# A change to a kernel

A Trainium2 kernel in Tile. Each change is traced through the code before it is run; then its result is given, and at the end why.

## The inputs

From the reference program:

~~~python
kernel_name = 'mk_gnn_preln_d1_gnn_r8_ca77dd'
_drawn_inputs = setup_inputs
def setup_inputs(seed: int=0):
    np.random.seed(seed)
    _w = jnp.asarray
    def _rec_inputs():
        import jax
        import jax.numpy as jnp
        _gk = jax.random.key(seed)
        x = -0.000202 + 1 * jax.random.normal(jax.random.fold_in(_gk, 1), (6250, 128), jnp.float32)
        src = jax.random.randint(jax.random.fold_in(_gk, 2), (200000,), 0, 6250, jnp.int32)
        dst = jnp.minimum((6250 * jax.random.uniform(jax.random.fold_in(_gk, 3), (200000,)) ** 2.0).astype(jnp.int32), 49999)
        _o = jnp.argsort(dst, stable=True)
        src = src[_o]
        dst = dst[_o]
        edge_attr_20 = jax.random.uniform(jax.random.fold_in(_gk, 11), (200000, 20), jnp.float32, 0.0, 1)
        edge_weight1 = jax.random.uniform(jax.random.fold_in(_gk, 13), (200000, 1), jnp.float32, 0.0, 1)
        return (x, src, dst, edge_attr_20, edge_weight1)
    x, src, dst, edge_attr_20, edge_weight1 = _rec_inputs()
    def _L0_gnn_setup():
        import jax, jax.numpy as jnp
        import numpy as np
        N_ATOMS = 6250
        N_PAIRS = 200000
        F = 128
        NF = 128
        RBF = 20
        LOG2 = float(np.log(2.0))
        def shifted_softplus(x):
            return jax.nn.softplus(x) - LOG2
        key = jax.random.key(seed)
        ks = jax.random.split(key, 12)
        inv = lambda n: 1.0 / np.sqrt(n)
        return {'atomic_embedding': jax.random.normal(ks[0], (N_ATOMS, F), jnp.float32), 'pair_indices': jax.random.randint(ks[1], (2, N_PAIRS), 0, N_ATOMS, jnp.int32), 'f_ij': jax.random.uniform(ks[2], (N_PAIRS, RBF), jnp.float32), 'f_ij_cutoff': jax.random.uniform(ks[3], (N_PAIRS, 1), jnp.float32), 'W_in': jax.random.normal(ks[4], (F, NF), jnp.float32) * inv(F), 'W_f1': jax.random.normal(ks[5], (RBF, NF), jnp.float32) * inv(RBF), 'b_f1': jnp.zeros((NF,), jnp.float32), 'W_f2': jax.random.normal(ks[6], (NF, NF), jnp.float32) * inv(NF), 'b_f2': jnp.zeros((NF,), jnp.float32), 'W_o1': jax.random.normal(ks[7], (NF, F), jnp.float32) * inv(NF), 'b_o1': jnp.zeros((F,), jnp.float32), 'W_o2': jax.random.normal(ks[8], (F, F), jnp.float32) * inv(F), 'b_o2': jnp.zeros((F,), jnp.float32)}
    _L0_gnn_all = _L0_gnn_setup()
    _L0_gnn_in = {k: v for k, v in _L0_gnn_all.items() if k in ('W_in', 'W_f1', 'b_f1', 'W_f2', 'b_f2', 'W_o1', 'b_o1', 'W_o2', 'b_o2')}
    del _L0_gnn_all
    return {'x': x, 'src': src, 'dst': dst, 'edge_attr_20': edge_attr_20, 'edge_weight1': edge_weight1, 'L0_gnn_W_in': _L0_gnn_in['W_in'], 'L0_gnn_W_f1': _L0_gnn_in['W_f1'], 'L0_gnn_b_f1': _L0_gnn_in['b_f1'], 'L0_gnn_W_f2': _L0_gnn_in['W_f2'], 'L0_gnn_b_f2': _L0_gnn_in['b_f2'], 'L0_gnn_W_o1': _L0_gnn_in['W_o1'], 'L0_gnn_b_o1': _L0_gnn_in['b_o1'], 'L0_gnn_W_o2': _L0_gnn_in['W_o2'], 'L0_gnn_b_o2': _L0_gnn_in['b_o2']}
def setup_inputs(seed=0):
    import zlib
    import numpy as np
    out = dict(_drawn_inputs(seed))
    spreads = {'L0_gnn_b_f1': (0.0, 0.1),
     'L0_gnn_b_f2': (0.0, 0.1),
     'L0_gnn_b_o1': (0.0, 0.1),
     'L0_gnn_b_o2': (0.0, 0.1)}
    factors = {}
    for name, (base, spread) in spreads.items():
        noise = np.random.default_rng([zlib.crc32(name.encode()), seed]).standard_normal(out[name].shape)
        drawn = base * np.exp(spread * noise) if base else spread * noise
        out[name] = jnp.asarray(drawn.astype(out[name].dtype))
    for name, factor in factors.items():
        out[name] = (out[name] * factor).astype(out[name].dtype)
    return out
~~~

## The kernel

This version passes the check below.

~~~python
from contextlib import ExitStack
import concourse.bass as bass
import concourse.tile as tile
from concourse import mybir
from concourse._compat import with_exitstack
F32 = mybir.dt.float32
BF16 = mybir.dt.bfloat16
I32 = mybir.dt.int32
I16 = mybir.dt.int16
F16 = mybir.dt.float16
AF = mybir.ActivationFunctionType
ALU = mybir.AluOpType
AX = mybir.AxisListType
PSUM = bass.MemoryType.PSUM
DRAM = bass.MemoryType.DRAM
SP = mybir.EngineType.SP
EPS = 1e-5
P = 128
SC = 1024
SEG = 512
SLOW = (2, 2, 2, 2)
FAST = (3, 3, 2)
HALF_RATE = (2, 2)
FIRST = ([1, 3], [5, 7])
PREP_GAP = 9
TAIL_AHEAD = 5
FLAG_AT = 40
WIN = 42
NR = 3 * WIN
NACC = 4
EARLY_N = 256
@with_exitstack
def tile_gnn(ctx: ExitStack, tc: tile.TileContext, x, fB, cT, srcT, srcr, dstr, win_, wf1, wf2, bias, bo1c, wo1,
             wo2, consts, ident, out, n_edges):
    nc = tc.nc
    N = out.shape[0]
    NP = x.shape[0]
    NB, RB, BE = fB.shape
    EP = NB * BE
    KF = 6 * RB
    K1 = KF + 3
    FE = RB * BE // P
    NSC = EP // SC
    HALF = NSC // 2
    NCH = -(-n_edges // P)
    NQ = -(-NCH // 4)
    NPT = NP // P
    groups = node_groups(NP)
    tgroups = [(g * 512, min(4, (NP - g * 512) // P)) for g in range(-(-NP // 512))]
    NG = len(groups)
    caps = base_caps(NP, NSC)
    ACC_R = NP + P
    ZR = 10 if ACC_R % 10 == 0 else 1
    K1_END, K2_END, K3_END = 2, 8, 140
    Z2, Z3 = [0,0,1,1,2,2,3,3,4,4], [12+3*j for j in range(10)]
    CE = min(128, EP // P)
    spread = big(NSC)
    rounds, dense_units = dense_plan(NQ, NP, prep_start(NG)) if spread else ([], {})
    dense_slot = {q: (k, j) for k, qs in enumerate(rounds) for j, q in enumerate(qs)}
    order = {}
    for q in range(NQ):
        if q not in dense_slot:
            for c in range(min(4, NCH - 4 * q)):
                order[4 * q + c] = len(order)
    RET = max(120, len(order) - 64)
    cp = ctx.enter_context(tc.tile_pool(name="cp", bufs=1))
    dp = ctx.enter_context(tc.tile_pool(name="dp", bufs=1, space=DRAM))
    edge = ctx.enter_context(ExitStack())
    ld = edge.enter_context(tc.tile_pool(name="ld", bufs=3))
    wk = edge.enter_context(tc.tile_pool(name="wk", bufs=2))
    sp_ = edge.enter_context(tc.tile_pool(name="sp", bufs=4))
    ps = edge.enter_context(tc.tile_pool(name="ps", bufs=2, space=PSUM))
    accs = []
    for k in range(NACC):
        a_ = dp.tile([ACC_R, P], F32, name=f"acc{k}")
        accs.append(a_)
    tab = dp.tile([NP * 3, P], BF16, name="tab")
    reld = dp.tile([NSC, SC], BF16, name="reld")
    src16 = dp.tile([NSC, SC], I16, name="src16")
    fsd = dp.tile([NB, 6, RB * BE], BF16, name="fsd")
    con = cp.tile([P, 16], F32, name="con")
    loads = {}
    st = {}
    fst = {}
    idt = cp.tile([P, P], F32, name="idt")
    x_sb = cp.tile([P, NPT, P], F32, name="x_sb")
    win_sb = cp.tile([P, P], F32, name="win_sb")
    w1f = cp.tile([K1, P], F32, name="w1f")
    w2 = cp.tile([P, P], F32, name="w2")
    bf = cp.tile([3, P], F32, name="bf")
    bo2b = cp.tile([P, P], F32, name="bo2b")
    bo1_sb = cp.tile([P, 1], F32, name="bo1_sb")
    nbo1 = cp.tile([P, 1], F32, name="nbo1")
    srcT_sb = cp.tile([P, EP // P], I32, name="srcT_sb")
    cT_sb = cp.tile([P, EP // P], F32, name="cT_sb")
    wo1_sb = cp.tile([P, P], F32, name="wo1_sb")
    wo2_sb = cp.tile([P, P], F32, name="wo2_sb")
    accT = cp.tile([P, NP], F32, name="accT")
    zero = accT[:, :ACC_R // ZR] if ZR > 1 else cp.tile([P, ACC_R], F32, name="zero")
    iot = cp.tile([P, 512], F16, name="iot")
    rowid = con[:, 0:1]
    wgt = con[:, 1:2]
    wgt2 = con[:, 2:3]
    trash = con[:, 3:4]
    half = con[:, 4:5]
    def zero_piece(eng, k, j, parts=1):
        v = accs[k].rearrange("(p t) f -> p (t f)", p=P).rearrange("p (r e) -> r p e", r=ZR)
        w = ACC_R // ZR // parts
        for h in range(parts):
            eng.dma_start(v[j][:, h * w:(h + 1) * w], zero[:, :w])
    def xt_load(g):
        o, T = groups[g]
        nc.sync.dma_start(x_sb[:, o // P:o // P + T], x[o:o + T * P, :].rearrange("(t p) f -> p t f", p=P))
    pst = {}
    def prep_stat(g):
        o, T = groups[g]
        bn = wk.tile([P, 4, 6], F32, tag="bn", name="bn", bufs=1)
        mv = wk.tile([P, 4, 2], F32, tag="mv", name="mv", bufs=1)
        for t in range(T):
            nc.vector.bn_stats(bn[:, t], x_sb[:, o // P + t])
        for t in range(T):
            nc.vector.bn_aggr(mv[:, t], bn[:, t])
        var = wk.tile([P, 4], F32, tag="var", name="var", bufs=1)
        nc.vector.tensor_scalar(var[:, :T], mv[:, :T, 1], EPS, None, op0=ALU.add)
        pst[g] = {"mv": mv, "var": var}
    def prep_rs0(g):
        T = groups[g][1]
        r0 = wk.tile([P, 4], F32, tag="r0", name="r0", bufs=1)
        nc.scalar.activation(r0[:, :T], pst[g]["var"][:, :T], AF.Ln)
        nc.scalar.activation(r0[:, :T], r0[:, :T], AF.Exp, scale=-0.5)
        pst[g]["r0"] = r0
    def prep_norm(g):
        o, T = groups[g]
        rs = wk.tile([P, 4], F32, tag="rs", name="rs", bufs=1)
        r0 = pst[g]["r0"]
        nc.vector.tensor_tensor(rs[:, :T], r0[:, :T], r0[:, :T], op=ALU.mult)
        nc.vector.tensor_tensor(rs[:, :T], rs[:, :T], pst[g]["var"][:, :T], op=ALU.mult)
        nc.vector.tensor_scalar(rs[:, :T], rs[:, :T], -0.5, 1.5, op0=ALU.mult, op1=ALU.add)
        nc.vector.tensor_tensor(rs[:, :T], rs[:, :T], r0[:, :T], op=ALU.mult)
        xn = wk.tile([P, 4, P], F32, tag="rm", name="xn", bufs=1)
        for t in range(T):
            nc.vector.tensor_scalar(xn[:, t], x_sb[:, o // P + t], pst[g]["mv"][:, t, 0:1], rs[:, t:t + 1],
                                    op0=ALU.subtract, op1=ALU.mult)
        pst[g]["xn"] = xn
    def prep_tp(g):
        T = groups[g][1]
        hps = ps.tile([P, 4, P], F32, tag="W", name="hps")
        for t in range(T):
            nc.tensor.transpose(hps[:, t, :], pst[g]["xn"][:, t, :], idt)
        pst[g]["hps"] = hps
    def prep_relu(g):
        T = groups[g][1]
        h = wk.tile([P, 4, P], F32, tag="h", name="h", bufs=1)
        nc.scalar.activation(h[:, :T], pst[g]["hps"][:, :T], AF.Relu)
        pst[g]["h"] = h
    def prep_mm(g):
        T = groups[g][1]
        xps = ps.tile([P, 4, P], F32, tag="W", name="xps")
        for t in range(T):
            nc.tensor.matmul(xps[:, t, :], pst[g]["h"][:, t, :], win_sb, start=True, stop=True)
        pst[g]["xs"] = xps
    def prep_x1(g):
        T = groups[g][1]
        x3 = wk.tile([P, 4, 3, P], BF16, tag="x3", name="x3", bufs=1)
        nc.scalar.copy(x3[:, :T, 0], pst[g]["xs"][:, :T])
        pst[g]["x3"] = x3
    def prep_rm(g):
        T = groups[g][1]
        rm = wk.tile([P, 4, P], F32, tag="rm", name="rm", bufs=1)
        nc.vector.tensor_tensor(rm[:, :T], pst[g]["xs"][:, :T], pst[g]["x3"][:, :T, 0], op=ALU.subtract)
        pst[g]["rm"] = rm
    def prep_x2(g):
        T = groups[g][1]
        nc.scalar.copy(pst[g]["x3"][:, :T, 1], pst[g]["rm"][:, :T])
    def prep_x3(g):
        o, T = groups[g]
        w = T * P
        x3 = pst[g]["x3"]
        nc.vector.tensor_tensor(x3[:, :T, 2], pst[g]["rm"][:, :T], x3[:, :T, 1], op=ALU.subtract)
        tab_write(g)
    def tab_write(g):
        o, T = groups[g]
        nc.sync.dma_start(tab[o * 3:(o + T * P) * 3, :].rearrange("(t p k) f -> p t k f", t=T, k=3),
                          pst[g]["x3"][:, :T])
        del pst[g]
    def fb_load(b):
        t_ = ld.tile([P, FE], F32, tag="fb", name="fb", bufs=2)
        nc.sync.dma_start(t_, fB[b].rearrange("r e -> (r e)").rearrange("(p e) -> p e", p=P))
        fst[b] = {"f": t_}
    def fb_1(b):
        f3 = wk.tile([P, 3, FE], BF16, tag="f3", name="f3", bufs=2)
        nc.scalar.copy(f3[:, 0], fst[b]["f"])
        fst[b]["f3"] = f3
    def fb_2(b):
        fr = wk.tile([P, FE], F32, tag="fr", name="fr", bufs=1)
        nc.vector.tensor_tensor(fr, fst[b]["f"], fst[b]["f3"][:, 0], op=ALU.subtract)
        fst[b]["fr"] = fr
    def fb_3(b):
        nc.scalar.copy(fst[b]["f3"][:, 1], fst[b]["fr"])
    def fb_4(b):
        f3 = fst[b]["f3"]
        nc.vector.tensor_tensor(f3[:, 2], fst[b]["fr"], f3[:, 1], op=ALU.subtract)
        v = fsd[b].rearrange("g (p e) -> p g e", p=P)
        nc.sync.dma_start(v[:, 0:3], f3[:, 0:1].to_broadcast([P, 3, FE]))
        nc.sync.dma_start(v[:, 3:5], f3[:, 1:2].to_broadcast([P, 2, FE]))
        nc.sync.dma_start(v[:, 5:6], f3[:, 2:3])
        del fst[b]
    def load_sc(s):
        n = min(SC, NQ * SEG - s * SC)
        pp, hh, nh = s % HALF, s // HALF, n // SEG
        top = caps[s]
        ft = fts[s % len(fts)]
        b, o = s * SC // BE, s * SC % BE
        nc.sync.dma_start(ft[:KF, :n], fsd[b].rearrange("g (r e) -> (g r) e", r=RB)[:, o:o + n])
        sb = ld.tile([P, SC], I16, tag="sb", name="sb")
        nc.sync.dma_start(sb[:, :n], src16[s:s + 1, :n].to_broadcast([P, n]))
        rb = ld.tile([NR, SC], BF16, tag="rb", name="rb")
        nc.sync.dma_start(rb[:, :n], reld[s:s + 1, :n].to_broadcast([NR, n]))
        wn = ld.tile([NR, 2, P], BF16, tag="wn", name="wn")
        _, regs = nc.values_load_multi_w_load_instructions(
            base_i[pp:pp + 1, hh, 0:nh], engines=[SP], min_val=0, max_val=top,
            skip_runtime_bounds_check_because="clamped on the chip to [0, top]")
        for j in range(nh):
            nc.sync.dma_start(wn[:, j, :], tab[bass.ds(regs[j] * 3, NR), :])
        loads[s] = (ft, sb, rb, wn)
    def s1_pe(q):
        ft = loads[q // 2][0]
        j = q % 2
        z = ps.tile([P, 512], F32, tag="z", name="z")
        nc.tensor.matmul(z, ws, ft[:K1, j * SEG:(j + 1) * SEG], start=True, stop=True)
        st[q] = {"z": z}
    def s1_exp(q):
        e = wk.tile([P, 512], F32, tag="e", name="e")
        nc.scalar.activation(e, st[q]["z"], AF.Abs)
        nc.scalar.activation(e, e, AF.Exp, scale=-1.0)
        st[q]["e"] = e
    def s1_ln(q):
        l = wk.tile([P, 512], F32, tag="l", name="l")
        nc.scalar.activation(l, st[q]["e"], AF.Ln, bias=half, scale=0.5)
        st[q]["l"] = l
    def s1_oh(q):
        rb = loads[q // 2][2]
        j = q % 2
        oh = wk.tile([NR, 512], BF16, tag="oh", name="oh")
        nc.vector.tensor_scalar(oh, rb[:, j * SEG:(j + 1) * SEG], rowid[:NR], None, op0=ALU.is_equal)
        st[q]["oh"] = oh
    def s1_eq(q):
        if q in dense_slot:
            return
        sb = loads[q // 2][1]
        j = q % 2
        eq = wk.tile([P, 4, P], F32, tag="eq", name="eq", bufs=3)
        nc.vector.tensor_tensor(eq, sb[:, j * SEG:(j + 1) * SEG].rearrange("p (c i) -> p c i", c=4),
                                srcT_sb[:, q * 4:q * 4 + 4].unsqueeze(2).to_broadcast([P, 4, P]), op=ALU.is_equal)
        st[q]["eq"] = eq
    def s1_guard(q):
        a = wk.tile([P, 512], F32, tag="a", name="a")
        nc.vector.scalar_tensor_tensor(a, st[q]["z"], 0.0, st[q]["l"], op0=ALU.max, op1=ALU.add)
        st[q]["a"] = a
    def nchunks(q):
        return min(4, NCH - 4 * q)
    def s2_pe_x(q):
        wn = loads[q // 2][3]
        j = q % 2
        xg = ps.tile([P, 4, P], F32, tag="xg", name="xg", bufs=1)
        for c in range(4):
            nc.tensor.matmul(xg[:, c, :], st[q]["oh"][:, c * P:(c + 1) * P], wn[:, j, :], start=True, stop=True)
        st[q]["xg"] = xg
    def s2_pe_w(q):
        W = ps.tile([P, 4, P], F32, tag="W", name="W")
        nc.tensor.matmul(W.rearrange("p c f -> p (c f)"), ones3[:, :P], b2rep.rearrange("k c f -> k (c f)"),
                         start=True, stop=False)
        for c in range(4):
            nc.tensor.matmul(W[:, c, :], st[q]["a"][:, c * P:(c + 1) * P], w2, start=False, stop=(c == 3))
        st[q]["W"] = W
    def s2_copy(q):
        xc = wk.tile([P, 4, P], F32, tag="xc", name="xc")
        for c in range(4):
            nc.scalar.mul(xc[:, c, :], st[q]["xg"][:, c, :], cT_sb[:, 4 * q + c:4 * q + c + 1])
        st[q]["xc"] = xc
    def s2_m(q):
        m = ms[q % 3]
        nc.vector.tensor_tensor(m[:, :, :P], st[q]["W"], st[q]["xc"], op=ALU.mult)
        st[q]["m"] = m
    def s3_pe(q):
        if q in dense_slot:
            return
        m = st[q]["m"]
        st[q]["p"] = []
        for h in range(2):
            pp = ps.tile([P, 2, 256], F32, tag="P", name="pp")
            for c in range(2):
                k = 2 * h + c
                nc.tensor.matmul(pp[:, c, :129], st[q]["eq"][:, k, :], m[:, k, :129], start=True, stop=True)
            st[q]["p"].append(pp)
    def s3_copy(q, h):
        if q in dense_slot:
            if h == 0:
                s4_part(q, 0)
            return
        if h == 0:
            st[q]["s"] = sp_.tile([P, 4, 132], F32, tag="s", name="s")
        nc.scalar.copy(st[q]["s"][:, 2 * h:2 * h + 2, :129], st[q]["p"][h][:, :, :129])
    def s3_idx(q):
        if q in dense_slot:
            s4_rem(q, 1)
            return
        s = st[q]["s"]
        jf = sp_.tile([P, 4], F32, tag="jf", name="jf")
        if late.get("jg") != q // 8:
            late["jg"] = q // 8
            late["jd"] = sp_.tile([P, 32], F32, tag="jd", name="jd", bufs=2)
            q8 = q // 8 * 32
            n8 = min(32, EP // P - q8)
            nc.vector.tensor_scalar(late["jd"][:, :n8], srcT_sb[:, q8:q8 + n8], trash, None, op0=ALU.subtract)
        jd = late["jd"][:, 4 * (q % 8):4 * (q % 8) + 4]
        ji = sp_.tile([P, 4], I32, tag="ji", name="ji")
        nc.vector.scalar_tensor_tensor(jf, s[:, :, 128], wgt2, jd, op0=ALU.is_lt, op1=ALU.mult)
        nc.vector.tensor_scalar(ji, jf, trash, None, op0=ALU.add)
        st[q]["ji"] = ji
    def acc_of(k):
        if k < K1_END:
            return 0
        if k < K2_END:
            return k % 2
        if k < K3_END:
            return k % 3
        if k < RET:
            return k % 4
        return 1 + k % 3
    def s4_part(q, k):
        r_, j = dense_slot[q]
        if j == 0 and k == 0:
            parts[r_] = wk.tile([P, 8, 3, P], BF16, tag="parts", name="parts")
            sfs[r_] = wk.tile([P, 8], F32, tag="sf", name="sf")
        src_ = st[q]["m"][:, :, :P] if k == 0 else st[q]["rem"]
        nc.scalar.copy(parts[r_][:, 4 * j:4 * j + 4, k], src_)
    def s4_rem(q, k):
        r_, j = dense_slot[q]
        pt = parts[r_][:, 4 * j:4 * j + 4]
        if k == 1:
            rem = wk.tile([P, 4, P], F32, tag="rem", name="rem", bufs=1)
            nc.vector.tensor_tensor(rem, st[q]["m"][:, :, :P], pt[:, :, 0], op=ALU.subtract)
            nc.vector.tensor_copy(sfs[r_][:, 4 * j:4 * j + 4], srcT_sb[:, 4 * q:4 * q + 4])
            st[q]["rem"] = rem
        else:
            nc.vector.tensor_tensor(pt[:, :, 2], st[q]["rem"], pt[:, :, 1], op=ALU.subtract)
            del st[q]
    def unit_oh(u):
        r_, b, d = u
        w = min(512, NP - b * 512)
        oh = wk.tile([P, 512], BF16, tag="doh", name="doh", bufs=6)
        nc.vector.tensor_scalar(oh[:, :w], iot[:, :w], float(512 * b), sfs[r_][:, d:d + 1], op0=ALU.add,
                                op1=ALU.is_equal)
        dst_[u] = oh
    def unit_mm(u):
        r_, b, d = u
        w = min(512, NP - b * 512)
        if d == 0:
            dst_["dn"] = ps.tile([P, 512], F32, tag="dn", name="dn", bufs=1)
        oh = dst_.pop(u)
        for k in range(3):
            nc.tensor.matmul(dst_["dn"][:, :w], parts[r_][:, d, k], oh[:, :w], start=(d == 0 and k == 0),
                             stop=(d == 4 * len(rounds[r_]) - 1 and k == 2))
    def unit_evac(r_, b):
        w = min(512, NP - b * 512)
        v = accT[:, b * 512:b * 512 + w]
        if r_ == 0:
            nc.vector.tensor_copy(v, dst_.pop("dn")[:, :w])
        else:
            nc.vector.tensor_tensor(v, dst_.pop("dn")[:, :w], v, op=ALU.add)
    parts, sfs, dst_ = {}, {}, {}
    def s3_scatter(q):
        if q in dense_slot:
            return
        for c in range(nchunks(q)):
            nc.gpsimd.indirect_dma_start(
                out=accs[acc_of(order[4 * q + c])][:, :],
                out_offset=bass.IndirectOffsetOnAxis(ap=st[q]["ji"][:, c:c + 1], axis=0), in_=st[q]["s"][:, c, :P],
                in_offset=None, compute_op=ALU.add)
        del st[q]
    idx = {}
    late = {}
    def load_idx(s):
        dst_sb = wk.tile([HALF, SC], I32, tag="idx", name="dst_sb", bufs=2)
        nc.sync.dma_start(dst_sb, dstr[s * HALF:(s + 1) * HALF])
        src_i = wk.tile([HALF, SC], I32, tag="idx", name="src_i", bufs=2)
        nc.sync.dma_start(src_i, srcr[s * HALF:(s + 1) * HALF])
        idx[s] = (dst_sb, src_i)
    def src_cast(s, eng):
        s16 = wk.tile([HALF, SC], I16, tag="s16", name="s16", bufs=1)
        eng.tensor_copy(s16, idx[s][1])
        nc.sync.dma_start(src16[s * HALF:(s + 1) * HALF, :], s16)
    with tc.manual_schedule():
        nc.scalar.preload_act_table_set("natural_log_exp_and_others")
        nc.gpsimd.memset(zero, 0.0)
        for j in range(ZR * 4 // 10):
            zero_piece(nc.gpsimd, 0, j)
        fts = []
        for i in range(3):
            ft_ = cp.tile([P, SC], BF16, name=f"ft{i}")
            fts.append(ft_)
            nc.gpsimd.memset(ft_[96:P, :], 1.0)
        nc.gpsimd.iota(iot, pattern=[[1, 512]], base=0, channel_multiplier=0, allow_small_or_imprecise_dtypes=True)
        xt_load(0)
        nc.scalar.dma_start(con, consts)
        fb_load(0)
        nc.scalar.dma_start(idt, ident)
        load_idx(0)
        nc.sync.dma_start(win_sb, win_)
        nc.sync.dma_start(w1f, wf1)
        nc.sync.dma_start(srcT_sb[:, :CE], srcT[:, :CE])
        nc.sync.dma_start(w2, wf2)
        nc.sync.dma_start(bf, bias[0:1, :].to_broadcast([3, P]))
        nc.sync.dma_start(cT_sb[:, :CE], cT[:, :CE])
        base_i = cp.tile([HALF, 2, 2], I32, name="base_i")
        ext = cp.tile([HALF, 4], F32, name="ext")
        onesc = cp.tile([P, 1], F32, name="onesc")
        ones3 = cp.tile([3, 512], BF16, name="ones3")
        nc.vector.memset(onesc, 1.0)
        def split3(dst, src, rows, c0, tag):
            p = cp.tile([rows, 3, P], BF16, name=f"{tag}_parts")
            r = cp.tile([rows, P], F32, name=f"{tag}_rem")
            nc.vector.tensor_copy(p[:, 0], src)
            nc.vector.tensor_tensor(r, src, p[:, 0], op=ALU.subtract)
            nc.vector.tensor_copy(p[:, 1], r)
            nc.vector.tensor_tensor(p[:, 2], r, p[:, 1], op=ALU.subtract)
            nc.vector.tensor_scalar(dst, p[:, 0], con[:rows, c0:c0 + 1], None, op0=ALU.mult)
            for k in range(1, 3):
                nc.vector.scalar_tensor_tensor(dst, p[:, k], con[:rows, c0 + k:c0 + k + 1], dst, op0=ALU.mult,
                                               op1=ALU.add)
        def rel(s):
            dst_sb = idx[s][0]
            nc.vector.tensor_scalar(base_i[:, s, :], dst_sb[:, ::SEG], con[:HALF, 5 + s:6 + s], 0.0, op0=ALU.min,
                                    op1=ALU.max)
            rel_f = wk.tile([HALF, SC], F32, tag="rel_f", name="rel_f", bufs=1)
            nc.vector.tensor_tensor(
                rel_f.rearrange("p (h e) -> p h e", h=2), dst_sb.rearrange("p (h e) -> p h e", h=2),
                base_i[:, s, :].unsqueeze(2).to_broadcast([HALF, 2, SEG]), op=ALU.subtract)
            rel_b = wk.tile([HALF, SC], BF16, tag="rel_b", name="rel_b", bufs=1)
            nc.vector.tensor_scalar(rel_b, rel_f, 255.0, None, op0=ALU.min)
            nc.sync.dma_start(reld[s * HALF:(s + 1) * HALF, :], rel_b)
            return rel_f
        def rel_ext(s, rel_f):
            nc.vector.tensor_reduce(ext[:, s:s + 1], rel_f, axis=AX.X, op=ALU.max)
            nc.vector.tensor_reduce(ext[:, 2 + s:3 + s], rel_f, axis=AX.X, op=ALU.min)
        prep_stat(0)
        prep_rs0(0)
        fb_1(0)
        prep_norm(0)
        prep_tp(0)
        fb_2(0)
        prep_relu(0)
        prep_mm(0)
        fb_3(0)
        fb_4(0)
        rel0 = rel(0)
        prep_x1(0)
        prep_rm(0)
        prep_x2(0)
        prep_x3(0)
        src_cast(0, nc.gpsimd)
        ws = cp.tile([K1, P], BF16, name="ws")
        split3(ws, w1f, K1, 7, "w1")
        load_sc(0)
        nc.vector.memset(ones3, 1.0)
        b2p = cp.tile([3, P], BF16, name="b2p")
        split3(b2p, bf, 3, 10, "b2")
        b2rep = cp.tile([3, 4, P], BF16, name="b2rep")
        nc.gpsimd.tensor_copy(b2rep, b2p.unsqueeze(1).to_broadcast([3, 4, P]))
        for j in range(ZR * 4 // 10, ZR):
            zero_piece(nc.gpsimd, 0, j)
        ms = []
        for i in range(3):
            m_ = cp.tile([P, 4, 132], F32, name=f"m{i}")
            nc.vector.tensor_copy(m_[:, :, 128:129], wgt.unsqueeze(1).to_broadcast([P, 4, 1]))
            ms.append(m_)
        if NQ > 2:
            load_sc(1)
        if NB > 1:
            fb_load(1)
        for j in range(ZR):
            zero_piece(nc.sync, 1, j)
        hooks = {}
        def at(i, point, fn, *a):
            hooks.setdefault((i, point), []).append((fn, a))
        def run(i, point):
            for fn, a in hooks.pop((i, point), []):
                fn(*a)
        def late_cols():
            nc.sync.dma_start(srcT_sb[:, CE:], srcT[:, CE:])
            nc.sync.dma_start(cT_sb[:, CE:], cT[:, CE:])
        if spread:
            at(3, "D2", rel_ext, 0, rel0)
        else:
            rel_ext(0, rel0)
        if CE < EP // P:
            at(20, "L", late_cols)
        def second_half():
            r = rel(1)
            src_cast(1, nc.vector)
            rel_ext(1, r)
        if spread:
            at(12, "L", load_idx, 1)
            at(14, "D2", second_half)
        else:
            load_idx(1)
            second_half()
        for j in range(ZR):
            at(Z2[j] if spread else 0, "L", zero_piece, nc.sync, 2, j)
        for j in range(ZR):
            at(Z3[j] if spread else 0, "L", zero_piece, nc.sync, 3, j)
        for g in range(1, NG):
            if not spread:
                xt_load(g)
                for fn in (prep_stat, prep_rs0, prep_norm, prep_tp, prep_relu, prep_mm, prep_x1, prep_rm, prep_x2,
                           prep_x3):
                    fn(g)
                continue
            t0 = prep_start(g)
            at(t0 - 3, "L", xt_load, g)
            at(t0 - 1, "D2", prep_stat, g)
            at(t0, "A1", prep_rs0, g)
            at(t0, "D2", prep_norm, g)
            at(t0 + 1, "PE2", prep_tp, g)
            at(t0 + 2, "A1", prep_relu, g)
            at(t0 + 2, "PE2", prep_mm, g)
            at(t0 + 3, "A1", prep_x1, g)
            at(t0 + 3, "D1", prep_rm, g)
            at(t0 + 3, "A2", prep_x2, g)
            at(t0 + 3, "D2", prep_x3, g)
        for b in range(1, NB):
            t0 = 2 if b == 1 else 8 * b - 8
            if b > 1:
                at(max(0, t0 - 3), "L", fb_load, b)
            at(t0, "A1", fb_1, b)
            at(t0, "D2", fb_2, b)
            at(t0 + 1, "A1", fb_3, b)
            at(t0 + 1, "D2", fb_4, b)
        mid = NQ // 2 if spread else 0
        def late_loads():
            nc.sync.dma_start(bo2b, bias[1:2, :].to_broadcast([P, P]))
            nc.sync.dma_start(bo1_sb, bo1c)
            nc.sync.dma_start(wo1_sb, wo1)
            nc.sync.dma_start(wo2_sb, wo2)
        def late_bias():
            nc.vector.tensor_scalar(nbo1, bo1_sb, -1.0, None, op0=ALU.mult)
            bb = wk.tile([P, 4, P], F32, tag="rm", name="bb", bufs=1)
            nc.vector.tensor_copy(bb[:, 0], bo1_sb.to_broadcast([P, P]))
            bps = ps.tile([P, 4, P], F32, tag="W", name="bps")
            nc.tensor.matmul(bps[:, 0], bb[:, 0], wo2_sb, start=True, stop=True)
            nc.vector.tensor_tensor(bo2b, bo2b, bps[:, 0], op=ALU.add)
        def r0_load(g):
            o, T = tgroups[g]
            t_ = ld.tile([P, 4, P], F32, tag="f3", name="r0t", bufs=2)
            nc.sync.dma_start(t_[:, :T], accs[0][o:o + T * P, :].rearrange("(t p) f -> p t f", p=P))
            pst["r", g] = t_
        def r0_tp(g):
            T = tgroups[g][1]
            tp = ps.tile([P, 4, P], F32, tag="dn", name="rtp", bufs=1)
            for t in range(T):
                nc.tensor.transpose(tp[:, t, :], pst["r", g][:, t, :], idt)
            pst["p", g] = tp
        def r0_add(g):
            o, T = tgroups[g]
            v = accT[:, o:o + T * P]
            u = pst["p", g].rearrange("p t f -> p (t f)")[:, :T * P]
            if rounds:
                nc.vector.tensor_tensor(v, u, v, op=ALU.add)
            else:
                nc.vector.tensor_copy(v, u)
        def x_bias(t):
            n = min(4, NPT - t)
            v = x_sb[:, t:t + n]
            nc.vector.tensor_tensor(v, v, bo2b.unsqueeze(1).to_broadcast([P, n, P]),
                                    op=ALU.add)
        at(mid, "L", late_loads)
        at(mid + 2 if spread else 0, "D2", late_bias)
        for t in range(0, NPT, 4):
            i = mid + 8 * (t // 4) if spread else 0
            at(min(i + 4, NQ + 1), "D2", x_bias, t)
        for g in range(len(tgroups)):
            i = NQ - (len(order) - RET) // 4 + 3 + g if spread else NQ + 2
            at(min(i, NQ + 2), "L", r0_load, g)
            at(min(i + 2, NQ + 3), "PE2", r0_tp, g)
            at(min(i + 3, NQ + 4), "D1", r0_add, g)
        for q in dense_slot:
            at(q + 3, "A1", s4_part, q, 1)
            at(q + 3, "D1", s4_rem, q, 2)
        for i, us in dense_units.items():
            for u in us:
                at(i - 1, "D1", unit_oh, u)
                at(i, "PE2", unit_mm, u)
                if u[2] == 4 * len(rounds[u[0]]) - 1:
                    at(i + 1, "D0", unit_evac, u[0], u[1])
        flagf = cp.tile([HALF, 4], F32, name="flagf")
        flag1 = cp.tile([1, 1], F32, name="flag1")
        flagi = cp.tile([1, 1], I32, name="flagi")
        def flag_pe():
            nc.vector.tensor_scalar(flagf[:, 0:2], ext[:, 0:2], float(WIN), None, op0=ALU.is_ge)
            nc.vector.tensor_scalar(flagf[:, 2:4], ext[:, 2:4], 0.0, None, op0=ALU.is_lt)
            late["fps"] = ps.tile([P, 4], F32, tag="W", name="fps")
            nc.tensor.matmul(late["fps"][:1, :], onesc[:HALF], flagf, start=True, stop=True)
        def flag_dve():
            nc.vector.tensor_reduce(flag1, late["fps"][:1, :], axis=AX.X, op=ALU.max)
            nc.vector.tensor_scalar(flagi, flag1, 0.0, float(NCH), op0=ALU.is_gt, op1=ALU.mult)
        at(FLAG_AT if spread else NQ + 3, "PE2", flag_pe)
        at(FLAG_AT + 1 if spread else NQ + 4, "D1", flag_dve)
        cut = NQ - 8 if spread else NQ + 5
        def iteration(i):
            if i % 2 == 0 and i // 2 + 2 <= (NQ - 1) // 2:
                load_sc(i // 2 + 2)
            run(i, "L")
            run(i, "D0")
            if i < NQ:
                s1_pe(i)
                s1_exp(i)
                s1_ln(i)
                s1_oh(i)
                s1_eq(i)
            run(i, "A1")
            run(i, "D1")
            if 0 <= i - 1 < NQ:
                s2_pe_x(i - 1)
                s2_pe_w(i - 1)
                s2_copy(i - 1)
            if i < NQ:
                s1_guard(i)
            if 0 <= i - 1 < NQ:
                s2_m(i - 1)
            if 0 <= i - 2 < NQ:
                s3_pe(i - 2)
                s3_copy(i - 2, 0)
                s3_copy(i - 2, 1)
            run(i, "PE2")
            run(i, "A2")
            if 0 <= i - 2 < NQ:
                s3_idx(i - 2)
            run(i, "D2")
            if 0 <= i - 2 < NQ:
                s3_scatter(i - 2)
        for i in range(cut):
            iteration(i)
    trips = nc.values_load(flagi, min_val=0, max_val=NCH, skip_runtime_bounds_check_because="0 or the number of chunks")
    with tc.For_i(0, trips, 1) as ci:
        dcol = wk.tile([P, 1], I32, bufs=1, tag="dcol", name="dcol")
        nc.sync.dma_start(dcol, dstr.rearrange("s (e o) -> (s e) o", o=1)[bass.ds(ci * P, P), :])
        rcol = wk.tile([P, 1], BF16, bufs=1, tag="rcol", name="rcol")
        nc.sync.dma_start(rcol, reld.rearrange("s (e o) -> (s e) o", o=1)[bass.ds(ci * P, P), :])
        scol = wk.tile([P, 1], I32, bufs=1, tag="scol", name="scol")
        nc.sync.dma_start(scol, srcr.rearrange("s (e o) -> (s e) o", o=1)[bass.ds(ci * P, P), :])
        ccol = wk.tile([P, 1], F32, bufs=1, tag="ccol", name="ccol")
        nc.sync.dma_start(ccol, cT[:, bass.ds(ci, 1)])
        sb = wk.tile([P, P], I32, bufs=1, tag="fsb", name="fsb")
        nc.sync.dma_start(sb, srcr.rearrange("s e -> (s e)")[bass.ds(ci * P, P)].unsqueeze(0).to_broadcast([P, P]))
        ft = wk.tile([P, P], BF16, bufs=1, tag="fft", name="fft")
        nc.vector.memset(ft[96:P, :], 1.0)
        fsel = fsd.rearrange("b g (r e) -> b (g r) e", r=RB)
        nc.sync.dma_start(ft[:KF, :], fsel[bass.ds(ci // (BE // P), 1), :, bass.ds((ci % (BE // P)) * P, P)]
                          .rearrange("o m e -> (o m) e"))
        x3 = wk.tile([P, 3, P], BF16, bufs=1, tag="fx3", name="fx3")
        nc.gpsimd.indirect_dma_start(out=x3.rearrange("p k f -> p (k f)"), out_offset=None,
                                     in_=tab.rearrange("(n k) f -> n (k f)", k=3),
                                     in_offset=bass.IndirectOffsetOnAxis(ap=dcol[:, 0:1], axis=0))
        ok = wk.tile([P, 4], F32, bufs=1, tag="ok", name="ok")
        nc.vector.tensor_scalar(ok[:, 0:1], rcol, float(WIN), None, op0=ALU.is_ge)
        nc.vector.tensor_scalar(ok[:, 1:2], rcol, 0.0, None, op0=ALU.is_lt)
        nc.vector.tensor_tensor(ok[:, 2:3], ok[:, 0:1], ok[:, 1:2], op=ALU.add)
        nc.vector.tensor_tensor(ok[:, 3:4], ok[:, 2:3], ccol, op=ALU.mult)
        xw = wk.tile([P, P], F32, bufs=1, tag="fxw", name="fxw")
        nc.vector.tensor_tensor(xw, x3[:, 0], x3[:, 1], op=ALU.add)
        nc.vector.tensor_tensor(xw, xw, x3[:, 2], op=ALU.add)
        z = ps.tile([P, P], F32, tag="z", name="fz")
        nc.tensor.matmul(z, ws, ft[:K1, :], start=True, stop=True)
        e = wk.tile([P, P], F32, bufs=1, tag="fe", name="fe")
        nc.scalar.activation(e, z, AF.Abs)
        nc.scalar.activation(e, e, AF.Exp, scale=-1.0)
        nc.scalar.activation(e, e, AF.Ln, bias=half, scale=0.5)
        a = wk.tile([P, P], F32, bufs=1, tag="fa", name="fa")
        nc.vector.scalar_tensor_tensor(a, z, 0.0, e, op0=ALU.max, op1=ALU.add)
        W = ps.tile([P, P], F32, tag="W", name="fW")
        nc.tensor.matmul(W, ones3[:, :P], b2rep[:, 0, :], start=True, stop=False)
        nc.tensor.matmul(W, a, w2, start=False, stop=True)
        m = wk.tile([P, 132], F32, bufs=1, tag="fm", name="fm")
        nc.vector.tensor_copy(m[:, 128:129], wgt)
        nc.vector.scalar_tensor_tensor(m[:, :P], W, ok[:, 3:4], xw, op0=ALU.mult, op1=ALU.mult)
        eq = wk.tile([P, P], F32, bufs=1, tag="feq", name="feq")
        nc.vector.tensor_tensor(eq, sb, scol.to_broadcast([P, P]), op=ALU.is_equal)
        pp = ps.tile([P, 132], F32, tag="P", name="fpp")
        nc.tensor.matmul(pp[:, :129], eq, m[:, :129], start=True, stop=True)
        s = wk.tile([P, P], F32, bufs=1, tag="fs", name="fs")
        nc.scalar.copy(s, pp[:, :P])
        dlt = wk.tile([P, 2], F32, bufs=1, tag="dlt", name="dlt")
        nc.vector.tensor_scalar(dlt[:, 0:1], scol, trash, None, op0=ALU.subtract)
        nc.vector.scalar_tensor_tensor(dlt[:, 1:2], pp[:, 128:129], wgt2, dlt[:, 0:1], op0=ALU.is_lt, op1=ALU.mult)
        ji = wk.tile([P, 1], I32, bufs=1, tag="fji", name="fji")
        nc.vector.tensor_scalar(ji, dlt[:, 1:2], trash, None, op0=ALU.add)
        nc.gpsimd.indirect_dma_start(out=accs[1][:, :], out_offset=bass.IndirectOffsetOnAxis(ap=ji[:, 0:1], axis=0),
                                     in_=s, in_offset=None, compute_op=ALU.add)
    with tc.manual_schedule():
        for i in range(cut, NQ + 5):
            iteration(i)
        assert not hooks, hooks.keys()
    edge.close()
    la = ctx.enter_context(tc.tile_pool(name="la", bufs=TAIL_AHEAD + 2))
    tk = ctx.enter_context(tc.tile_pool(name="tk", bufs=3))
    pt = ctx.enter_context(tc.tile_pool(name="pt", bufs=2, space=PSUM))
    with tc.manual_schedule():
        tl = {}
        TG = len(tgroups)
        def t_load(g, k):
            o, T = tgroups[g]
            t_ = la.tile([P, 4, P], F32, tag=f"a{k}", name="ta_in")
            nc.sync.dma_start(t_[:, :T], accs[k][o:o + T * P, :].rearrange("(t p) f -> p t f", p=P))
            tl.setdefault(g, {})[k] = t_
        def t_sum1(g):
            T = tgroups[g][1]
            a2 = tl[g][2]
            nc.gpsimd.tensor_tensor(a2[:, :T], a2[:, :T], tl[g][3][:, :T], op=ALU.add)
        def t_sum2(g):
            T = tgroups[g][1]
            a1 = tl[g][1]
            eng = nc.vector if g % 2 else nc.gpsimd
            eng.tensor_tensor(a1[:, :T], a1[:, :T], tl[g][2][:, :T], op=ALU.add)
        def t_tp(g):
            tp = pt.tile([P, 4, P], F32, tag="tp", name="tp")
            for t in range(tgroups[g][1]):
                nc.tensor.transpose(tp[:, t, :], tl[g][1][:, t, :], idt)
            tl[g]["tp"] = tp
        def t_cp(g):
            o, w = tgroups[g][0], tgroups[g][1] * P
            oT = tk.tile([P, 512], F32, tag="oT", name="oT")
            nc.vector.tensor_tensor(oT[:, :w], tl[g]["tp"].rearrange("p t f -> p (t f)")[:, :w], accT[:, o:o + w],
                                    op=ALU.add)
            tl[g]["oT"] = oT
        def t_z(g):
            w = tgroups[g][1] * P
            z = pt.tile([P, 512], F32, tag="z", name="tz", bufs=4)
            nc.tensor.matmul(z[:, :w], wo1_sb, tl[g]["oT"][:, :w], start=True, stop=True)
            tl[g]["z"] = z
        def t_ln(g):
            w = tgroups[g][1] * P
            z = tl[g]["z"]
            e = tk.tile([P, 512], F32, tag="e", name="te")
            nc.scalar.activation(e[:, :w], z[:, :w], AF.Abs, bias=bo1_sb)
            nc.scalar.activation(e[:, :w], e[:, :w], AF.Exp, scale=-1.0)
            l = tk.tile([P, 512], F32, tag="l", name="tl")
            nc.scalar.activation(l[:, :w], e[:, :w], AF.Ln, bias=half, scale=0.5)
            tl[g]["l"] = l
        def t_act(g):
            w = tgroups[g][1] * P
            a = tk.tile([P, 512], F32, tag="a", name="ta")
            nc.vector.scalar_tensor_tensor(a[:, :w], tl[g]["z"][:, :w], nbo1, tl[g]["l"][:, :w], op0=ALU.max,
                                           op1=ALU.add)
            tl[g]["act"] = a
        def t_y(g):
            y = pt.tile([P, 4, P], F32, tag="y", name="ty")
            for t in range(tgroups[g][1]):
                nc.tensor.matmul(y[:, t, :], tl[g]["act"][:, t * P:(t + 1) * P], wo2_sb, start=True, stop=True)
            tl[g]["y"] = y
        def t_out(g):
            o, T = tgroups[g]
            w = T * P
            y = tk.tile([P, 4, P], F32, tag="yo", name="yo")
            nc.vector.tensor_tensor(y[:, :T], tl[g]["y"][:, :T], x_sb[:, o // P:o // P + T, :], op=ALU.add)
            full = min(T, max(0, (N - o) // P))
            if full:
                nc.sync.dma_start(out[o:o + full * P, :].rearrange("(t p) f -> p t f", p=P), y[:, :full])
            rest = min(N - o, w) - full * P
            if rest > 0:
                nc.sync.dma_start(out[o + full * P:o + full * P + rest, :], y[:rest, full, :])
            del tl[g]
        ends = [1 + (len(order) + j) % 3 for j in range(3)]
        for g in range(0, min(TAIL_AHEAD, TG), 2):
            for k in ends:
                for h in range(g, min(g + 2, TAIL_AHEAD, TG)):
                    t_load(h, k)
        for j in range(-1, TG + 4):
            if TAIL_AHEAD <= j + TAIL_AHEAD < TG:
                for k in (1, 2, 3):
                    t_load(j + TAIL_AHEAD, k)
            if j + 1 < TG:
                t_sum1(j + 1)
                t_sum2(j + 1)
            if 0 <= j < TG:
                t_tp(j)
            if 0 <= j - 1 < TG:
                t_cp(j - 1)
                t_z(j - 1)
            if 0 <= j - 3 < TG:
                t_act(j - 3)
                t_y(j - 3)
            if 0 <= j - 1 < TG:
                t_ln(j - 1)
            if 0 <= j - 4 < TG:
                t_out(j - 4)
def dense_plan(nq, n, busy):
    nb = -(-n // 512)
    rounds, units = [], {}
    i, prev = 8, 0
    while True:
        for size in (2, 1):
            r, t, plan = len(rounds), i, []
            for b in range(nb):
                d = 0
                for k in (SLOW if t < busy or b % 2 else FAST) if size == 2 else HALF_RATE:
                    plan += [(t, (r, (b + 2) % nb, d + j)) for j in range(k)]
                    d += k
                    t += 1
            if t <= nq - 13:
                break
        else:
            return rounds, units
        rounds.append((FIRST[r] if r < 2 else [prev + 8, prev + 24])[:size])
        for j, u in plan:
            units.setdefault(j, []).append(u)
        prev, i = i, t
def node_groups(n):
    first = min(EARLY_N, n)
    return [(0, first // P)] + [(o, min(2, (n - o) // P)) for o in range(first, n, 256)]
def big(n_sc):
    return n_sc >= 64
def prep_start(g):
    return 6 + PREP_GAP * (g - 1)
def base_caps(n, n_sc):
    groups = node_groups(n)
    caps = []
    for s in range(n_sc):
        ready = n
        if big(n_sc) or s < 2:
            for g in range(1, len(groups)):
                if prep_start(g) + 3 >= 2 * s - 4:
                    ready = groups[g][0]
                    break
        caps.append(ready - WIN)
    return caps
def _layout(inputs):
    import numpy as np
    p = "L0_gnn_"
    x = np.asarray(inputs["x"])
    src, dst = np.asarray(inputs["src"]), np.asarray(inputs["dst"])
    f, c = np.asarray(inputs["edge_attr_20"]), np.asarray(inputs["edge_weight1"])
    n, e = x.shape[0], src.shape[0]
    rb = f.shape[1]
    be = 4 * SC
    np_ = -(-n // P) * P
    ep = -(-e // be) * be
    pad = ep - e
    xp = np.pad(x, ((0, np_ - n), (0, 0)))
    fp = np.pad(f, ((0, pad), (0, 0)))
    srcp = np.pad(src, (0, pad))
    dstp = np.pad(dst, (0, pad), mode="edge")
    n_sc = ep // SC
    caps = np.array(base_caps(np_, n_sc), np.float32)
    lane = np.arange(P)
    con = np.zeros((P, 16), np.float32)
    con[:, 0] = lane // 3
    con[:, 1] = np.power(3.0, 63.0 - lane)
    con[:, 2] = 2.0 * con[:, 1]
    con[:, 3] = np_ + lane
    con[:, 4] = 0.5
    con[:n_sc // 2, 5] = caps[:n_sc // 2]
    con[:n_sc // 2, 6] = caps[n_sc // 2:]
    part = np.array([0, 1, 2, 0, 1, 0])
    for r in range(6 * rb + 3):
        con[r, 7 + (part[r // rb] if r < 6 * rb else r - 6 * rb)] = 1.0
    for r in range(3):
        con[r, 10 + r] = 1.0
    idt = np.eye(P).astype(np.float32)
    wf1, bf1 = np.asarray(inputs[p + "W_f1"]), np.asarray(inputs[p + "b_f1"])
    return {
        "x": xp,
        "fB": fp.reshape(-1, be, rb).transpose(0, 2, 1),
        "cT": np.pad(c[:, 0], (0, pad)).reshape(-1, P).T,
        "srcT": srcp.reshape(-1, P).T,
        "srcr": srcp.reshape(-1, SC),
        "dstr": dstp.reshape(-1, SC),
        "win": np.asarray(inputs[p + "W_in"]),
        "wf1": np.concatenate([wf1] * 6 + [bf1[None]] * 3, 0),
        "wf2": np.asarray(inputs[p + "W_f2"]),
        "bias": np.stack([np.asarray(inputs[p + "b_f2"]), np.asarray(inputs[p + "b_o2"])]),
        "bo1": np.asarray(inputs[p + "b_o1"]).reshape(-1, 1),
        "wo1": np.asarray(inputs[p + "W_o1"]),
        "wo2": np.asarray(inputs[p + "W_o2"]),
        "consts": con,
        "ident": idt,
    }
def kernel(**inputs):
    import numpy as np
    import concourse.bacc as bacc
    from concourse.bass_utils import run_bass_kernel_spmd
    n_nodes, n_edges = inputs["x"].shape[0], inputs["src"].shape[0]
    nc = bacc.Bacc("TRN2", target_bir_lowering=False, num_devices=1)
    arrays, args = {}, []
    for name, a in _layout(inputs).items():
        a = np.ascontiguousarray(a)
        arrays[f"in_{name}_dram"] = a
        args.append(nc.dram_tensor(f"in_{name}_dram", a.shape, mybir.dt.from_np(a.dtype), kind="ExternalInput").ap())
    args.append(nc.dram_tensor("out_0_dram", (n_nodes, P), F32, kind="ExternalOutput").ap())
    with tile.TileContext(nc) as tc:
        tile_gnn(tc, *args, n_edges)
    r = run_bass_kernel_spmd(nc, [arrays], core_ids=[0])
    return r.results[0]["out_0_dram"]
~~~

## The check

Each version is built for the chip and then run in the instruction-level simulator with its race detector on. The run must end, and the outputs must be finite and agree with the reference within bounds. A version can fail by a data race, a semaphore race, a deadlock, NaN or inf, wrong values, a read of memory that it has not written, or a refusal by the build. The simulator fills memory that was never written with NaN and refuses most reads of bytes that still belong to an earlier tile. Tile gives a tile its slot at its first write; tiles of one tag take their slots in the order in which the code first writes them, while other ready work may be reordered; a deadlock over slots is found when the kernel is built.

## Change 1, to the kernel above

~~~diff
--- before.py
+++ after.py
@@ -20,7 +20,8 @@
 SEG = 512
 SLOW = (2, 2, 2, 2)
 FAST = (3, 3, 2)
-HALF_RATE = (2, 2)
+LAST = (4,)
+EARLY = 0
 FIRST = ([1, 3], [5, 7])
 PREP_GAP = 9
 TAIL_AHEAD = 5
@@ -557,7 +558,7 @@
             pst["r", g] = t_
         def r0_tp(g):
             T = tgroups[g][1]
-            tp = ps.tile([P, 4, P], F32, tag="dn", name="rtp", bufs=1)
+            tp = ps.tile([P, 4, P], F32, tag="W", name="rtp")
             for t in range(T):
                 nc.tensor.transpose(tp[:, t, :], pst["r", g][:, t, :], idt)
             pst["p", g] = tp
@@ -606,7 +607,6 @@
             nc.vector.tensor_scalar(flagi, flag1, 0.0, float(NCH), op0=ALU.is_gt, op1=ALU.mult)
         at(FLAG_AT if spread else NQ + 3, "PE2", flag_pe)
         at(FLAG_AT + 1 if spread else NQ + 4, "D1", flag_dve)
-        cut = NQ - 8 if spread else NQ + 5
         def iteration(i):
             if i % 2 == 0 and i // 2 + 2 <= (NQ - 1) // 2:
                 load_sc(i // 2 + 2)
@@ -639,8 +639,9 @@
             run(i, "D2")
             if 0 <= i - 2 < NQ:
                 s3_scatter(i - 2)
-        for i in range(cut):
+        for i in range(NQ + 5):
             iteration(i)
+        assert not hooks, hooks.keys()
     trips = nc.values_load(flagi, min_val=0, max_val=NCH, skip_runtime_bounds_check_because="0 or the number of chunks")
     with tc.For_i(0, trips, 1) as ci:
         dcol = wk.tile([P, 1], I32, bufs=1, tag="dcol", name="dcol")
@@ -697,10 +698,6 @@
         nc.vector.tensor_scalar(ji, dlt[:, 1:2], trash, None, op0=ALU.add)
         nc.gpsimd.indirect_dma_start(out=accs[1][:, :], out_offset=bass.IndirectOffsetOnAxis(ap=ji[:, 0:1], axis=0),
                                      in_=s, in_offset=None, compute_op=ALU.add)
-    with tc.manual_schedule():
-        for i in range(cut, NQ + 5):
-            iteration(i)
-        assert not hooks, hooks.keys()
     edge.close()
     la = ctx.enter_context(tc.tile_pool(name="la", bufs=TAIL_AHEAD + 2))
     tk = ctx.enter_context(tc.tile_pool(name="tk", bufs=3))
@@ -770,11 +767,9 @@
             if rest > 0:
                 nc.sync.dma_start(out[o + full * P:o + full * P + rest, :], y[:rest, full, :])
             del tl[g]
-        ends = [1 + (len(order) + j) % 3 for j in range(3)]
-        for g in range(0, min(TAIL_AHEAD, TG), 2):
-            for k in ends:
-                for h in range(g, min(g + 2, TAIL_AHEAD, TG)):
-                    t_load(h, k)
+        for g in range(min(TAIL_AHEAD, TG)):
+            for k in (1, 2, 3):
+                t_load(g, k)
         for j in range(-1, TG + 4):
             if TAIL_AHEAD <= j + TAIL_AHEAD < TG:
                 for k in (1, 2, 3):
@@ -803,11 +798,11 @@
             r, t, plan = len(rounds), i, []
             for b in range(nb):
                 d = 0
-                for k in (SLOW if t < busy or b % 2 else FAST) if size == 2 else HALF_RATE:
+                for k in dense_rate(t, b, busy, nq, 4 * size):
                     plan += [(t, (r, (b + 2) % nb, d + j)) for j in range(k)]
                     d += k
                     t += 1
-            if t <= nq - 13:
+            if t <= nq + 3:
                 break
         else:
             return rounds, units
@@ -815,6 +810,18 @@
         for j, u in plan:
             units.setdefault(j, []).append(u)
         prev, i = i, t
+def dense_rate(t, b, busy, nq, total):
+    if t >= nq:
+        pat = LAST
+    elif t < EARLY or (t >= busy and b % 2 == 0):
+        pat = FAST
+    else:
+        pat = SLOW
+    out = []
+    while total > 0:
+        out.append(min(total, pat[len(out) % len(pat)]))
+        total -= out[-1]
+    return out
 def node_groups(n):
     first = min(EARLY_N, n)
     return [(0, first // P)] + [(o, min(2, (n - o) // P)) for o in range(first, n, 256)]
~~~

### Trace

1. The hunks, in order.
- Constants: `HALF_RATE` is replaced by `LAST = (4,)` and `EARLY = 0`.
- `r0_tp`: the tile `rtp` moves from PSUM tag "dn" (bufs=1) to tag "W" (pool default, 2 slots).
- `cut` is deleted.
- The first manual block now runs `range(NQ + 5)` and holds the `assert not hooks`.
- The second manual block after the `For_i` is deleted, so `edge.close()` follows the loop directly.
- The tail prefetch over `ends` becomes g by g, k = 1, 2, 3 (tags a1..a3).
- `dense_plan` calls `dense_rate`, and the limit becomes `nq + 3`. `dense_rate` is new.

2. Sizes. 200000 edges give EP = 49*4096 = 200704, NSC = 196, NCH = 1563, NQ = 391. NP = 6272, NPT = 49, NG = 25, 13 tgroups (the last with T=1), `busy = prep_start(25)` = 222. `spread` is true.

3. Dense plan by hand. Rounds 0 to 3 start at 8, 60, 112 and 164, 52 trips each (SLOW). Round 4 starts at 216: b0 to 220, b1 to 224, then six even b of 3 trips and five odd of 4, ending at 262. Rounds 5 and 6 take 45 each: 307, 352. Round 7 with size 2 reaches b11 at t=390 (SLOW, to 394) and b12 at 394 with `LAST`, two trips, to 396. The limit is 394, so it is rejected. Size 1 has total 4: even b gives (3,1), odd b (2,2), two trips each, ending at 378, which is accepted. Round 8 from 378 ends at 410 with size 2 and at 398 with size 1, both over 394, so the function returns.
Did the number of rounds change? Before, round 7 with size 2 ended at 397 > 378, and size 1 with (2,2) at 378 <= 378. The rounds are therefore the same eight, the last one q = 307+8 = 315, and only the even blocks of the last round go from (2,2) to (3,1).

4. Does (3,1) break the unit bookkeeping? For size 1, d runs 0,1,2 then 3; `stop` and the evacuation test `4 * len(rounds[...]) - 1` = 3 match. `start` falls at d=0, k=0. "doh" has 6 slots: iteration i makes the one-hots of i+1 at "D1", before i's matmuls at "PE2", so at most 3+2 = 5 live here and 3+3 = 6 in FAST sections. "dn" is one slot: evacuation is at i+1 "D0", the next block's first matmul at i+1 "PE2", so the read precedes the write. The total from `dense_rate` is 8 for FAST and 8 for SLOW, so no d is left out.

5. Is round 7's data ready? q=315 reaches `s4_part` at iteration 317, `s4_part(q,1)` and `s4_rem(q,2)` at 318. The first one-hot is at 351. "parts" has two slots; round 5's units end at 306, before 317. Closed.

6. Scatter order. Dense q are 15, so `len(order)` = 1563-60 = 1503 and RET = 1439, as before. Order 1439 is chunk 1499, q=374, scattered at iteration 376. From there `acc_of` returns 1 + k%3, never 0. `r0_load` starts at 391-16+3 = 378. Accumulator 0 is finished in code order before its first read, and the DRAM tile carries the tracked dependency.

7. The "W" tag. Could `rtp` starve `s2_pe_w`? At iteration 380: `s2_pe_w(379)` writes a W, then "PE2" writes rtp(0). At 381: "D1" runs `r0_add(0)` and releases rtp(0); then `s2_pe_w(380)` needs one slot, and W(379) was released by `s2_m(379)` in iteration 380. Then rtp(1) takes the slot that rtp(0) left. At the entry, rtp(0) at 380 takes W(378)'s slot, read by `s2_m(378)` in 379. Last: rtp(11) at 391 beside W(390); rtp(12) at 392; `r0_add(12)` at 393. Each release precedes its taker in engine order, so the two slots never wait in a circle.
Other W users: prep ends near 219, `flag_pe` at 40, `late_bias` at 197. None meets 380 to 392.

8. Does `r0_load(g+2)` at iteration 380+g "L" wait on `r0_tp(g)` of the same iteration, later in the code? Yes: tag "f3" has 2 slots. The SP queue then stands until PE transposes tile g. That transpose needs r0t(g), loaded two iterations earlier, a W slot (step 7), and PE work of iteration i whose superchunk was loaded at about i-4. `load_sc(i // 2 + 2)` comes before "L", so its DMAs are already issued. No PE work up to the transpose needs a later SP entry. No cycle.

9. PSUM contents in shared slots. The Trainium skill's PSUM page says `first_mm` clears the bits of the whole bank on the quadrants written. After rtp, W's slot is opened by `start=True` over [P,512], so every element is overwritten before `start=False` adds. rtp for T=1 writes 128 columns and `r0_add` reads `[:T * P]` = 128. Bank total: z 2, W 2, xg 1, P 2, dn 1 = 8, unchanged.

10. `r0_add` into `accT`. Round 0 wrote each block with `tensor_copy`, and the last evacuation falls at 378, before the first add at 381. Each v is defined when read.

11. Hooks. The latest are r0_add at 393, x_bias at 291+4 = 295, fb_4 at 376+1 and unit_evac at 378. `range(396)` pops them all, so the assertion holds. `HALF_RATE` and `cut` have no remaining use; `LAST`, `EARLY` and `dense_rate` are module-level.

12. Fallback loop moved to the end. Its inputs include `reld`, `tab`, `fsd`, `ws`, `b2rep`, `flagi` (iteration 41), all written before. Its only output is accs[1], added to after the ordinary scatters instead of between them; only `t_load` reads accs[1], after it. `r0_load` reads accs[0], untouched by the loop. With `trips` = 0 (at the sparse end 512 edges span about 32 nodes, under WIN = 42), is the tail still ordered behind scatters of accs[2] and accs[3] issued before the loop? Those accesses are on tracked tiles, and the skipped body does not touch accs[2] or accs[3]; Tile makes the waits for dependencies. For accs[1] the last traced writer is in the body, and the earlier scatters also have to be seen across it. How the loop's exit is emitted is not printed, but nothing hand-made is bypassed.

13. `edge.close()` right after the loop: the new pools reuse SBUF and PSUM of tiles whose accessors are all traced earlier. The three tail tags take 7 slots of 2048 bytes each, unchanged.

14. Tail loads. g = 0..4 with k = 1,2,3 write tags a1..a3 in g order. From j=0, g=5 onward. Load g needs tile g-7 freed; at j=g-5 the sums and `t_tp` of g-7 were issued at j=g-7 or before. `t_sum1(0)` at j=-1 finds `tl[0]` filled with all three keys. Closed.

15. Weighing. The plan is practically the same, and the loop move takes live tiles away from the loop. The riskiest new access is rtp in the W slots, closed by `r0_add` at "D1" before the next "PE2". A remaining small doubt is dependencies carried across the skipped loop. The forecast is a pass.

Verdict before the run: it passes the check (chance of passing: 91 in 100).

### Result

The version passed the check.

## Why change 1 passed

A near version deadlocked:

~~~text
DeadlockException: Deadlock detected!
Tile doh_29691 (needed by I-29692, InstTensorScalarPtr from kernel.py::354) is waiting for a slot of tag 'doh' (without tag= or offset=, a tile's tag is its name) of pool 'wk' (bufs=6); all of that tag's slots are held by doh_29679, doh_29681, doh_29683, doh_29685, doh_29687, doh_29689.
Tile W_29786 (needed by I-29787, InstMatmult from kernel.py::272) is waiting for a slot of tag 'W' (without tag= or offset=, a tile's tag is its name) of pool 'ps' (bufs=2); all of that tag's slots are held by W_29700, rtp_29723.
[cut]
~~~

From that version to this one:

~~~diff
--- before.py
+++ after.py
@@ -21,5 +21,5 @@
 SLOW = (2, 2, 2, 2)
 FAST = (3, 3, 2)
-LAST = (8,)
+LAST = (4,)
 EARLY = 0
 FIRST = ([1, 3], [5, 7])
@@ -807,10 +807,10 @@
         else:
             return rounds, units
-        rounds.append((FIRST[r] if r < 2 else [prev + 6, prev + 6 + (i - prev) // 2])[:size])
+        rounds.append((FIRST[r] if r < 2 else [prev + 8, prev + 24])[:size])
         for j, u in plan:
             units.setdefault(j, []).append(u)
         prev, i = i, t
 def dense_rate(t, b, busy, nq, total):
-    if t >= nq - 1:
+    if t >= nq:
         pat = LAST
     elif t < EARLY or (t >= busy and b % 2 == 0):
~~~

The tightest place is the pair of slot pools "doh" (`bufs=6`) and "W" (two slots). At "D1" of iteration i-1, `unit_oh` writes all one-hots of trip i; they are freed only by `unit_mm` at "PE2" of iteration i, behind `s2_pe_w`. A trip of more than six therefore stops VectorE before the `s2_m` and `r0_add` that free "W".

The near version did this. With `LAST = (8,)` and `t >= nq - 1`, round 7 at size 2 reaches 390, takes eight one-hots in each of two trips and ends at 392, within `nq + 3` = 394. The message shows six doh held and a seventh waiting, while `W_29786` waits on `W_29700` and `rtp_29723`. Likely these are the W of q 388 and the rtp of g 9, both awaiting VectorE.

Here `if t >= nq:` keeps the block starting at 390 on `SLOW`. Size 2 then ends at 396 and is rejected; size 1 ends at 378, and every round 8 overruns. `LAST` never enters an accepted plan. The peak is 3+3 = 6 in `FAST` trips, and the last round's units end before the first rtp at 380. The rule comes from the code's slot counts and the message.

On a chip. No chip run of this version is shown, and a pass in the simulator leaves that open.

The trace in hindsight. The forecast was right. Steps 3, 4 and 7 decided it: the rejected size 2 round, at most six "doh" live, and "W" freed before each taker. One slip: step 7, "prep ends near 219"; the last group is g=24, `prep_start(24)` = 213, so its last stage is at 216. Step 15 ranks rtp in "W" riskiest; the near run shows it together with the one-hot count, which step 4 had checked, though nowhere does the trace say that `LAST` goes unused. The open doubt in step 12, dependencies across the skipped loop, rested on unprinted loop emission; the pass settles it for this input in the simulator only. A run with `trips` above 0 is not run.

To carry over. When a planner's rates or limit change, recompute which trips it accepts, and count the one-hots written before the first matmul that frees them against the tag's `bufs`, together with the other slots whose release sits behind them on the same engine.
